# A change to a kernel

A Trainium2 kernel in raw Bass. Each change is traced through the code before it is run; then its result is given, and at the end why.

## The inputs

The reference program's inputs, by name, type and shape:

~~~text
x: float32 [8192, 64]
adj: int32 [8192, 8192]
L0_gnn_W: float32 [2, 64, 64]
L0_gnn_lin_w: float32 [2, 128, 32]
L0_gnn_lin_b: float32 [2, 32]
L0_gnn_attn: float32 [2, 32, 1]
L0_gnn_mlp_w: float32 [192, 64]
L0_gnn_mlp_b: float32 [64]
L1_gnn_weight: float32 [128, 64]
L1_gnn_bias: float32 [64]
~~~

## The kernel

This version passes the check below. Parts that the changes do not touch are left out, as marked.

~~~python
import concourse.bass as bass
from concourse import mybir
from contextlib import ExitStack
FP32 = mybir.dt.float32
BF16 = mybir.dt.bfloat16
FP16 = mybir.dt.float16
FP8 = mybir.dt.float8e3
U16 = mybir.dt.uint16
I32 = mybir.dt.int32
U32 = mybir.dt.uint32
U8 = mybir.dt.uint8
ALU = mybir.AluOpType
ACT = mybir.ActivationFunctionType
AX = mybir.AxisListType
RMAX = bass.bass_isa.ReduceOp.max
P = 128
N = 8192
C = 64
CE = C + 1
HID = 32
T = N // P
# ... lines 22 to 25 left out
NCH = N // CHJ
# ... lines 27 to 29 left out
IT = RG // P
NG = N // RG
# ... lines 32 to 38 left out
MC = 2 * C + 1
HC = 2 * C + 2
NW = 3 * HC + C
# ... lines 42 to 51 left out
KB = 1024
# ... lines 53 to 59 left out
        self.eng, self.sem, self.k = eng, sem, 0
# ... lines 61 to 64 left out
    def mark(self, ins):
        self.k += 1
        ins.then_inc(self.sem, 1)
    def sync(self):
        self.eng.wait_ge(self.sem, self.k)
def gnn_program(nc, x, adj, w, lin_w, lin_b, attn, mlp_w, mlp_b, w1, bias1, out):
    ctx = ExitStack()
    with ctx:
        def sb(name, shape, dt):
            return ctx.enter_context(nc.sbuf_tensor(name, shape, dt))
        def sem(name):
            return ctx.enter_context(nc.semaphore(name))
# ... lines 77 to 83 left out
        hw = sb("hw", [P, T, CE], FP32)
# ... lines 85 to 113 left out
        wcat = sb("wcat", [P, 4 * HC], FP32)
        w16 = sb("w16", [P, 2, 4 * HC], FP16)
        wmx = sb("wmx", [P, 2, 2], FP32)
        mxr = sb("mxr", [2, 1], FP32)
        diag = sb("diag", [2, 2], FP32)
        ones2 = sb("ones2", [2, P], FP32)
        identf = sb("identf", [P, P], FP32)
# ... lines 121 to 128 left out
        bank = [ctx.enter_context(nc.psum_tensor(f"bank{i}", [P, 512], FP32)) for i in range(8)]
# ... lines 130 to 138 left out
        m0 = [at(78 * KB + 2 * ((k + 2) % 8) * KB, 2 * KB, FP32).rearrange("p (t c) -> p t c", c=C) for k in range(NG)]
# ... lines 140 to 165 left out
        acc_on = [bank[it // 2][:, (it % 2) * WC:(it % 2 + 1) * WC] for it in range(IT)]
        acc_off = [bank[4 + it // 3][:, (it % 3) * WF:(it % 3 + 1) * WF] for it in range(IT)]
        acc_m = [[bank[3 * h + it // 3][:, (it % 3) * MC:(it % 3 + 1) * MC] for it in range(IT)] for h in range(2)]
        tpb = bank[7]
        winv, ysc, yinv = wsc[:, 5:6], wsc[:, 6:7], wsc[:, 7:8]
# ... lines 171 to 194 left out
        mx_t, mx_d, mx_b = sem("max_transposed"), sem("max_diagonal"), sem("max_spread")
# ... lines 196 to 199 left out
        tT, hT_r, mm_done, mm_out, mm_v, d_r = (sem("h_transposed"), sem("ht_ready"), sem("products"), sem("products_taken"),
                                                sem("products_taken_by_vector"), sem("v_u_ready"))
        u_r, bv_r, w_first = sem("u_ready"), sem("v_scaled"), sem("first_tiles_split")
# ... lines 203 to 206 left out
        w_on, w_off, sch, w_y = sem("on_side_split"), sem("off_side_split"), sem("split_chain"), sem("y_split")
        sp_a, sp_h, sp_b, sp_m = sem("split_scaled"), sem("split_high"), sem("split_rest"), sem("split_middle")
        hs_r, mw_p, mw_r = sem("h_sum"), sem("mean_product"), sem("mean_ready")
        sgn, on_r, off_r, on_done, off_done = sem("ramps"), sem("on_ready"), sem("off_ready"), sem("on_used"), sem("off_used")
        on_sum, off_sum = sem("on_sums_done"), sem("off_sums_done")
        on_out = [sem(f"on_sums_taken{l}") for l in range(2)]
        off_out = [sem(f"off_sums_taken{l}") for l in range(2)]
        adj_in = [sem(f"adj_loaded{i}") for i in range(NA)]
        c_st = [sem(f"codes_stored{i}") for i in range(NP)]
        coded, pairs_r, packed_r, tp_done, p_in = sem("coded"), sem("pairs_packed"), sem("packed"), sem("codes_transposed"), sem("codes_taken")
        c_in = [sem(f"codes_loaded{i}") for i in range(NP)]
        red, ech, mn_r, ex_r = sem("sums_added"), sem("row_chain"), sem("exp_arg"), sem("exp_done")
        joined = sem("sums_joined")
        clip, at_r = sem("exp_arg_clipped"), sem("rows_divided")
        hg_in = [sem(f"h0_loaded{i}") for i in range(2)]
        xg_in = [sem(f"m0_m1_loaded{i}") for i in range(2)]
        xi_in = [sem(f"x_again_loaded{i}") for i in range(2)]
        g_cat, g_tT, g_hT, g_mm, g_x2, xm_r = sem("h2_split"), sem("h2_transposed"), sem("h2t_ready"), sem("h2_product"), sem("x2_ready"), sem("x_m0_m1_added")
        q_cat, q_tT, q_hT, q_mm, q_out = sem("h3_split"), sem("h3_transposed"), sem("h3t_ready"), sem("h3_products"), sem("h3_products_taken")
        lch, base_r = sem("norm_chain"), sem("base_ready")
        ys_a, ys_h, xy_r, n3_r, hi3_r, hi2_r = (sem("last_y_scaled"), sem("last_y_high"), sem("last_x_and_y"), sem("last_rows_normal"),
                                                sem("last_h3_high"), sem("last_h2_high"))
        base_st = [sem(f"base_stored{i}") for i in range(3)]
        mixed, eq, used, summed, taken, mch = sem("mixed"), sem("equal_one"), sem("eq_used"), sem("mean_sums_done"), sem("mean_sums_taken"), sem("mean_chain")
        bs_in = [sem(f"base_loaded{i}") for i in range(2)]
        o_r, o_st = sem("out_ready"), [sem(f"out_stored{i}") for i in range(2)]
# ... lines 233 to 239 left out
        with nc.Block() as block:
            @block.sync
            def _(sp):
                for k in range(4):
                    sp.dma_start(pairs(xq[k]), x_v[k]).then_inc(x_in[k], 16)
                for hf in range(2):
                    sp.dma_start(wcat[C * hf:C * (hf + 1), 0:2 * HC].rearrange("c (l x) -> c l x", x=HC)[:, :, 0:C],
# ... lines 247 to 275 left out
            def _(pool):
                nc.gpsimd.memset(identf[:, :], 0.0).then_inc(const, 1)
                nc.gpsimd.memset(ones2[:, :], 1.0).then_inc(const, 1)
                nc.gpsimd.memset(hw[:, :, C:CE], 1.0).then_inc(const, 1)
                nc.gpsimd.memset(meanw[:, C:CE], 1.0).then_inc(const, 1)
                nc.gpsimd.memset(wcat[:, 2 * HC + C:2 * HC + C + 2], 0.0).then_inc(const, 1)
# ... lines 282 to 285 left out
                nc.gpsimd.affine_select(out=identf[:, :], in_=identf[:, :], compare_op=ALU.not_equal, fill=1.0,
                                        base=0, pattern=[[-1, P]], channel_multiplier=1).then_inc(const, 1)
                pool.wait_ge(const, 6 + QC)
                nc.gpsimd.tensor_copy(identb[:, :], identf[:, :]).then_inc(const, 1)
                nc.gpsimd.tensor_copy(identh[:, :], identf[:, :]).then_inc(const, 1)
                def store_u(X):
                    k = X % NG
                    pool.wait_ge(u_r, 2 * NG + X + 1)
# ... lines 294 to 304 left out
                    l, g = G // NG, G % NG
                    pool.dma_start(ub[G % 2][:, :], u_d[l, g * RG:(g + 1) * RG].partition_broadcast(P)).then_inc(ub_in[G % 2], 16)
                def load_h0(E):
                    pool.wait_ge(h0_st, 16 * 4)
                    if E >= 2:
                        pool.wait_ge(h_r, h_done(E - 2))
                    pool.dma_start(hg[E % 2][:, :, :], dgrp(h0_d, E % NG)).then_inc(hg_in[E % 2], 16)
                for k in range(4):
                    pool.wait_ge(hn_r, k + 1)
                    pool.dma_start(h0_d.rearrange("p (t c) -> p t c", c=C)[:, quarter(k), :], hn[:, quarter(k), :]).then_inc(h0_st, 16)
                for k in range(NG):
                    if k == 4:
                        store_rows(0)
                    pool.wait_ge(mm_out, 3 * k + 3)
                    pool.dma_start(dgrp(m0_d, k), m0[k]).then_inc(m0_st[k], 16)
                    if k == 5:
                        load_u(0)
                        load_u(1)
                store_rows(1)
                for e in range(NG):
                    if e + 2 < NG:
                        load_u(e + 2)
                    if e == 0:
                        load_h0(0)
                        load_h0(1)
                    X = NG + e
                    store_u(X)
# ... lines 332 to 372 left out
            def _(act):
                def squares(k):
# ... lines 375 to 377 left out
                    nc.scalar.activation(hw[:, quarter(k), 0:C], hn[:, quarter(k), :], ACT.Square).then_inc(s_sq, 1)
                def high0(k):
                    act.wait_ge(hn_r, k + 1)
                    nc.scalar.activation(hcat0[:, quarter(k), 0:C], hn[:, quarter(k), :], ACT.Copy).then_inc(hi0_r, 1)
                def high(X):
# ... lines 383 to 385 left out
                    nc.scalar.activation(hcat[X % 2][:, :, 0:C], hb[X % 2][:, :, :], ACT.Copy, scale=hq[:, 0, 0:1]).then_inc(hi_r, 1)
                def high_half(X, h):
# ... lines 388 to 391 left out
                    nc.scalar.activation(hcat[X % 2][:, half, 0:C], hb[X % 2][:, half, :], ACT.Copy, scale=hq[:, 0, 0:1]).then_inc(hi_r, 1)
                def take_half(X, h, tb):
# ... lines 394 to 396 left out
                    nc.scalar.activation(hT[X % 2][:, 512 * h:512 * h + 512], tb[:, :].bitcast(FP16)[:, 512 * h:512 * h + 512], ACT.Copy,
                                         accum_out=hsum[:, X + h:X + h + 1]).then_inc(hT_r, 1)
                def take_ht(X, tb):
                    act.wait_ge(tT, X + 1)
                    if X >= 2:
                        act.wait_ge(mm_done, 3 * (X - 1))
                    nc.scalar.activation(hT[X % 2][:, :], tb[:, :].bitcast(FP16), ACT.Copy, accum_out=hsum[:, X:X + 1]).then_inc(hT_r, 1)
                def products(X, r, pb):
                    nt = min(3, IT - 3 * r)
                    t0 = IT * (X % NG) + 3 * r
                    pv = pb[:, 0:nt * HC].rearrange("p (t c) -> p t c", c=HC)
                    act.wait_ge(mm_done, 3 * X + r + 1)
                    if X < NG:
                        nc.scalar.activation(hw[:, t0:t0 + nt, 0:C], pv[:, :, 0:C], ACT.Copy, scale=winv)
                        nc.scalar.activation(m0[X][:, 3 * r:3 * r + nt, :], pv[:, :, C + 2:], ACT.Copy, scale=winv).then_inc(mm_out, 1)
                        return
                    if X >= NG + 2 and r == 0:
                        act.wait_ge(d_r, X - 1)
                        act.wait_ge(m_st[X % 2], 16 * ((X - NG) // 2))
                    if X < NG + 2 and r == 0:
                        act.wait_ge(u0_st[X % 2], 16)
                    if r == 0:
                        act.wait_ge(w_on, NCH)
                        act.wait_ge(w_off, NCH)
                    nc.scalar.activation(hw[:, t0:t0 + nt, 0:C], pv[:, :, 0:C], ACT.Copy, scale=hq[:, 0, 1:2])
                    nc.scalar.activation(stg[X % 2][:, 3 * r:3 * r + nt, :], pv[:, :, C:HC], ACT.Copy, scale=hq[:, 0, 1:2]).then_inc(mm_out, 1)
                def weight_exps(l):
                    act.wait_ge(ea, 2 * l + 1)
# ... lines 425 to 428 left out
                def ramps(l, n, q):
# ... lines 430 to 444 left out
                    for b in range(2):
                        t = c * TC + 2 * q + b
                        last = nc.scalar.activation(sv[:, b, :], ub[G % 2][:, :], ACT.Relu, bias=bigv[l][:, t:t + 1], scale=BIG)
                    last.then_inc(sgn, 1)
                def take_codes(n):
# ... lines 450 to 453 left out
                    nc.scalar.activation(pt[n % NP].bitcast(U16), tpb[:, :].bitcast(U16), ACT.Copy).then_inc(p_in, 1)
                def store_codes(n):
                    act.wait_ge(p_in, n + 1)
                    act.dma_start(codes_d[n], pt[n % NP]).then_inc(c_st[n % NP], 16)
                def scaled_sums(e):
# ... lines 459 to 461 left out
                    for it in range(IT):
# ... lines 463 to 465 left out
                        nc.scalar.activation(part5[:, it, 0:3, :], acc_on[it].rearrange("p (j c) -> p j c", c=CE), ACT.Copy,
                                             scale=rowf[:, t, 0:1]).then_inc(on_out[0], 1)
                    for it in range(IT):
# ... lines 469 to 471 left out
                        nc.scalar.activation(part5[:, it, 3:5, :], acc_off[it].rearrange("p (j c) -> p j c", c=CE), ACT.Copy,
                                             scale=rowf[:, t, 1:2]).then_inc(off_out[0], 1)
                def row_exp(E):
                    act.wait_ge(mn_r, E + 1)
                    if E < NG - 1:
                        for it in range(IT):
                            last = nc.scalar.activation(att[:, it, :], av[:, it, 0:C], ACT.Copy, scale=rd[:, it:it + 1])
                        last.then_inc(at_r, 1)
                        act.wait_ge(at_r, E + 1)
                        nc.scalar.activation(ee, att[:, :, :], ACT.Relu, scale=-1.0).then_inc(clip, 1)
                        act.wait_ge(clip, E + 1)
                    if E == 2 * NG - 1:
                        nc.scalar.activation(ee, att[:, :, :], ACT.Relu, scale=-1.0).then_inc(clip, 1)
                        act.wait_ge(clip, NG)
                    nc.scalar.activation(ee, ee, ACT.Exp, scale=-1.0 if E < NG - 1 or E == 2 * NG - 1 else 1.0).then_inc(ex_r, 1)
                def cast_high(l, c):
                    act.wait_ge(sp_a, 2 * nth(l, c))
                    nc.scalar.activation(wsplit[:, grp(c), 0:CE], av[:, :, :], ACT.Copy)
                    nc.scalar.activation(woff[:, grp(c), WO:WO + CE], po[:, :, :], ACT.Copy).then_inc(sp_h, 1)
                def cast_middle(l, c):
                    act.wait_ge(sp_b, nth(l, c))
                    nc.scalar.activation(wsplit[:, grp(c), CE:2 * CE], bb[:, :, :], ACT.Copy).then_inc(sp_m, 1)
                for hf in range(2):
                    rows = slice(C * hf, C * (hf + 1))
                    act.dma_start(wcat[rows, 0:3 * HC].rearrange("c (l x) -> c l x", x=HC)[:, :, C + 2:HC],
                                  mlp_w.rearrange("(l c) o -> c l o", c=C)).then_inc(wts, 16)
                    act.dma_start(wcat[rows, 2 * HC:2 * HC + C], w1[0:C, :]).then_inc(wts, 16)
                    act.dma_start(wcat[rows, 3 * HC:3 * HC + C], w1[C:2 * C, :]).then_inc(wts, 16)
# ... lines 500 to 505 left out
                for k in range(NG + 1):
                    if k < NG:
                        take_ht(k, bank[6 + k % 2])
                    if k >= 1:
                        for r in range(3):
                            products(k - 1, r, bank[3 * ((k - 1) % 2) + r])
# ... lines 512 to 553 left out
                take_half(X + 1, 1, bank[4])
                for r in range(3):
                    products(X + 1, r, bank[r])
# ... lines 557 to 569 left out
                def take_last_h3(e):
                    act.wait_ge(q_tT, e + 1)
                    act.wait_ge(q_mm, 2 * e)
                    nc.scalar.activation(hT[1][:, :], tpb[:, :].bitcast(FP16), ACT.Copy).then_inc(q_hT, 1)
                def take_last_h2(e):
                    act.wait_ge(g_tT, e + 1)
                    act.wait_ge(g_mm, e)
                    nc.scalar.activation(hT[0][:, :], tpb[:, :].bitcast(FP16), ACT.Copy).then_inc(g_hT, 1)
                def take_y(e, half, pb):
                    act.wait_ge(xy_r, 2 * (e - 5) + half + 1)
                    nc.scalar.activation(hw[:, IT * e + 4 * half:IT * e + 4 * half + 4, 0:C],
                                         pb[:, :].rearrange("p (t s c) -> p t s c", s=2, c=C)[:, :, 0, :], ACT.Copy, scale=winv).then_inc(q_out, 1)
                def cast_y(c):
                    act.wait_ge(ys_a, c - 4)
                    nc.scalar.activation(wf16[:, grp(c), 0:C], yb, ACT.Copy).then_inc(ys_h, 1)
                def high_last_h3(e):
                    act.wait_ge(n3_r, e - 5)
                    act.wait_ge(q_tT, e)
                    nc.scalar.activation(hcat[1][:, :, 0:C], cen, ACT.Copy).then_inc(hi3_r, 1)
                def high_last_h2(e):
                    act.wait_ge(h_r, h_done(NG + e))
                    act.wait_ge(g_tT, e)
                    nc.scalar.activation(hcat[0][:, :, 0:C], hb[(NG + e) % 2][:, :, :], ACT.Copy, scale=hq[:, 1, 0:1]).then_inc(hi2_r, 1)
# ... lines 593 to 601 left out
                take_y(6, 1, bank[6])
# ... lines 603 to 607 left out
                take_y(7, 1, bank[6])
# ... lines 609 to 619 left out
            def _(dve):
# ... lines 621 to 625 left out
                wc = Chain(dve, wch)
# ... lines 627 to 641 left out
                def centre(k):
                    dve.wait_ge(x_in[k], 16)
                    lc.mark(nc.vector.tensor_reduce(ln0[:, 0, quarter(k)], xq[k], AX.X, ALU.add))
# ... lines 645 to 647 left out
                def variance(k):
                    dve.wait_ge(s_sq, k + 1)
                    lc.mark(nc.vector.tensor_reduce(ln0[:, 1, quarter(k)], hw[:, quarter(k), 0:C], AX.X, ALU.add))
# ... lines 651 to 668 left out
                def columns_0(k, r):
                    nt = min(3, IT - 3 * r)
                    t0 = IT * k + 3 * r
                    pv = bank[3 * (k % 2) + r][:, 0:nt * HC].rearrange("p (t c) -> p t c", c=HC)
                    dve.wait_ge(mm_out, 3 * k + r + 1)
                    nc.vector.tensor_scalar(vu[:, :, t0:t0 + nt].rearrange("p s t -> p t s"), pv[:, :, C:C + 2], winv, None,
                                            ALU.mult).then_inc(u_r, 1)
                def u_rows(h, pb):
                    dve.wait_ge(ur_p, h + 1)
                    nc.vector.tensor_copy(urow[h], pb[0:16, 0:256]).then_inc(ur_r, 1)
                def largest_0(k):
                    dve.wait_ge(mm_out, 3 * k + 3)
                    nc.vector.tensor_reduce(pmx[:, 1, k:k + 1], hw[:, grp(k), 0:C], AX.XY, ALU.max, apply_absolute_value=True).then_inc(d_r, 1)
                def biased_0():
                    dve.wait_ge(u_r, 3 * NG)
                    nc.vector.tensor_scalar(bigv[0][:, :], vu[:, 0, :], cb[:, 0:1], BIG, ALU.add, ALU.mult).then_inc(bv_r, 1)
                def columns_out(X):
                    k = X % NG
                    s = stg[X % 2]
                    dve.wait_ge(mm_out, 3 * X + 3)
                    bc.sync()
                    nc.vector.tensor_copy(vu[:, :, grp(k)].rearrange("p s t -> p t s"), s[:, :, 0:2]).then_inc(u_r, 1)
                    bc.mark(nc.vector.tensor_scalar(bigv[1][:, grp(k)], s[:, :, 0], cb[:, 1:2], BIG, ALU.add, ALU.mult))
                    bc.sync()
                    nc.vector.tensor_reduce(pmx[:, 1, k:k + 1], hw[:, grp(k), 0:C], AX.XY, ALU.max, apply_absolute_value=True).then_inc(d_r, 1)
                def columns_last(X, r):
                    t0, nt = 3 * r, min(3, IT - 3 * r)
                    ts = slice(IT * (X % NG) + t0, IT * (X % NG) + t0 + nt)
                    s = stg[X % 2][:, t0:t0 + nt, :]
                    dve.wait_ge(mm_out, 3 * X + r + 1)
                    bc.sync()
                    last = nc.vector.tensor_copy(vu[:, :, ts].rearrange("p s t -> p t s"), s[:, :, 0:2])
                    if r == 2:
                        last.then_inc(u_r, 1)
# ... lines 703 to 705 left out
                    last = nc.vector.tensor_reduce(pmx[:, 1, X % NG + r:X % NG + r + 1], hw[:, ts, 0:C], AX.XY, ALU.max, apply_absolute_value=True)
# ... lines 707 to 711 left out
                def attention_vectors():
                    dve.wait_ge(wts_a, NWA)
                    wc.mark(nc.vector.tensor_tensor(lbp, lbb, atb, ALU.mult))
                    wc.mark(nc.vector.tensor_tensor(linp, lin, atb[0:C, :, :].unsqueeze(2).to_broadcast([C, 2, 2, HID]), ALU.mult))
                    wc.sync()
                    wc.mark(nc.vector.tensor_reduce(cb[:, :], lbp, AX.X, ALU.add))
                    nc.vector.tensor_reduce(la[:, :, :], linp, AX.X, ALU.add).then_inc(la_s, 1)
                def w_turned():
                    dve.wait_ge(wt_p, 1)
                    nc.vector.tensor_copy(wtd, bank[0][0:C, 0:2 * P].rearrange("p (l c) -> p l c", l=2)).then_inc(wt_s, 1)
                def weight_parts():
                    dve.wait_ge(wa_p, 1)
                    dve.wait_ge(wts, NWT)
                    wc.sync()
                    wc.mark(nc.vector.tensor_copy(wcat[:, 0:2 * HC].rearrange("c (l x) -> c l x", x=HC)[:, :, C:C + 2],
                                                  bank[1][:, 0:4].rearrange("p (l k) -> p l k", k=2)))
                    wc.sync()
                    dve.wait_ge(const, 8 + QC)
                    nc.vector.tensor_reduce(wmx[:, 0, 0:1], wcat[:, 0:NW], AX.X, ALU.max, apply_absolute_value=True).then_inc(wx_r, 1)
                    nc.vector.tensor_reduce(wmx[:, 0, 1:2], wcat[:, 2 * HC:2 * HC + C], AX.X, ALU.max,
                                            apply_absolute_value=True).then_inc(wx_r, 1)
                def max_row(n):
                    dve.wait_ge(mx_t, n + 1)
                    wc.mark(nc.vector.tensor_reduce(mxr[:, :], bank[3][0:2, 0:P], AX.X, ALU.max))
                    wc.sync()
                    nc.vector.tensor_scalar(diag[:, :], identf[0:2, 0:2], mxr[:, 0:1], None, ALU.mult).then_inc(mx_d, 1)
                def max_out(n, dst):
                    dve.wait_ge(mx_b, n + 1)
                    wc.mark(nc.vector.tensor_copy(dst, bank[3][:, P:P + 2]))
                    wc.sync()
                def weights_split():
                    wq = Chain(dve, wqs)
                    wq.step(nc.vector.tensor_scalar(wsc[:, 0:2], wmx[:, 1, :], 1e-30, None, ALU.max))
                    wq.step(nc.vector.tensor_scalar(wsc[:, 0:2].bitcast(U32), wsc[:, 0:2].bitcast(U32), 0x7F800000, None, ALU.bitwise_and))
                    wq.step(nc.vector.reciprocal(wsc[:, 2:4], wsc[:, 0:2]))
                    wq.mark(nc.vector.tensor_scalar(wsc[:, 4:5], wsc[:, 2:3], WTOP, None, ALU.mult))
                    wq.mark(nc.vector.tensor_scalar(wsc[:, 5:6], wsc[:, 0:1], 1.0 / WTOP, None, ALU.mult))
                    wq.mark(nc.vector.tensor_scalar(wsc[:, 6:7], wsc[:, 3:4], YTOP, None, ALU.mult))
                    wq.mark(nc.vector.tensor_scalar(wsc[:, 7:8], wsc[:, 1:2], 1.0 / YTOP, None, ALU.mult))
                    wq.sync()
                    wq.step(nc.vector.tensor_scalar(wcat[:, 0:NW], wcat[:, 0:NW], wsc[:, 4:5], None, ALU.mult))
                    wq.step(nc.vector.tensor_copy(w16[:, 0, 0:NW], wcat[:, 0:NW]))
                    wq.mark(nc.vector.tensor_scalar(ymul[:, :], fac[:, :], ysc, None, ALU.mult))
                    nc.vector.tensor_tensor(w16[:, 1, 0:NW], wcat[:, 0:NW], w16[:, 0, 0:NW], ALU.subtract).then_inc(w_ready, 1)
                def max_parts(l):
                    dve.wait_ge(u_r, 3 * NG + NG * l)
                    dve.wait_ge(d_r, NG * (l + 1))
                    nc.vector.tensor_reduce(hmx[:, 0, 0:1], vu[:, 0, :], AX.X, ALU.max).then_inc(vm, 1)
                    nc.vector.tensor_reduce(hmx[:, 0, 1:2], pmx[:, 1, 0:NG + 2 * l], AX.X, ALU.max).then_inc(vm, 1)
# ... lines 761 to 782 left out
                def row_args(l):
# ... lines 784 to 790 left out
                    bc.mark(nc.vector.tensor_scalar(hq[:, l, 1:2], hq[:, l, 1:2], winv, None, ALU.mult))
# ... lines 792 to 801 left out
                def split_first(l):
# ... lines 803 to 816 left out
                    sc.mark(nc.vector.tensor_tensor(full, hw[:, 0:2, :], on, ALU.mult))
                    sc.mark(nc.vector.tensor_tensor(small, hw[:, 0:2, :], off, ALU.mult))
# ... lines 819 to 827 left out
                def split(l, c):
# ... lines 829 to 837 left out
                    sc.mark(nc.vector.tensor_tensor(full, hw[:, ts, :], expv[:, ts, 0:1].to_broadcast([P, n, CE]), ALU.mult))
                    sc.mark(nc.vector.tensor_tensor(small, hw[:, ts, :], expv[:, ts, 1:2].to_broadcast([P, n, CE]), ALU.mult))
# ... lines 840 to 848 left out
                def split_scaled(l, c):
                    dve.wait_ge(w_on, NCH * l + c)
                    dve.wait_ge(w_off, NCH * l + c)
                    nc.vector.tensor_tensor(av[:, :, :], hw[:, grp(c), :], expv[:, grp(c), 0:1].to_broadcast([P, IT, CE]), ALU.mult).then_inc(sp_a, 1)
                    nc.vector.tensor_tensor(po[:, :, :], hw[:, grp(c), :], expv[:, grp(c), 1:2].to_broadcast([P, IT, CE]), ALU.mult).then_inc(sp_a, 1)
# ... lines 854 to 862 left out
                def on_mask(l, n, q):
                    U = LU * l + 4 * n + q
                    dve.wait_ge(sgn, U + 1)
                    on = w32(onb[U % NS])
                    nc.vector.scalar_tensor_tensor(on, on, word(BITS[q]), w32(pt[(NT * l + n) % NP]), ALU.bitwise_and,
                                                   ALU.bitwise_and).then_inc(on_r, 1)
                def off_mask(l, n, q):
                    U = LU * l + 4 * n + q
                    if U >= NO:
                        dve.wait_ge(off_done, U - NO + 1)
                    else:
                        dve.wait_ge(m0_st[U], 16)
                    dve.wait_ge(on_r, U + 1)
                    nc.vector.scalar_tensor_tensor(w32(offb[U % NO]), w32(pt[(NT * l + n) % NP]), word(BITS[q]), w32(onb[U % NS]),
                                                   ALU.bitwise_and, ALU.bitwise_xor).then_inc(off_r, 1)
# ... lines 878 to 885 left out
                def convert(n, h):
                    m = 2 * n + h
                    dve.wait_ge(adj_in[m % NA], 16 * (m // NA + 1))
                    if n > 0:
                        dve.wait_ge(packed_r, n)
                    nc.vector.tensor_scalar(code[:, 4 * h:4 * h + 4, :], adjb[m % NA], 1.375, 3.0, ALU.mult, ALU.min).then_inc(coded, 1)
                cq = w32(code.rearrange("p t j -> p (t j)")).rearrange("p (t h s w) -> p t h s w", t=IT, h=2, s=2)
                pk = w32(packed).rearrange("p (t k) -> p t k", t=IT)
                def pack_pairs(n):
                    dve.wait_ge(coded, 2 * n + 2)
                    nc.vector.scalar_tensor_tensor(cq[:, :, :, 0, :], cq[:, :, :, 1, :], 2, cq[:, :, :, 0, :], ALU.logical_shift_left,
                                                   ALU.bitwise_or).then_inc(pairs_r, 1)
                def pack(n):
                    dve.wait_ge(pairs_r, n + 1)
                    if n > 0:
                        dve.wait_ge(tp_done, n)
                    nc.vector.scalar_tensor_tensor(pk, cq[:, :, 1, 0, :], 4, cq[:, :, 0, 0, :], ALU.logical_shift_left,
                                                   ALU.bitwise_or).then_inc(packed_r, 1)
                def h_sums(l):
                    dve.wait_ge(hT_r, NG * (l + 1) + l)
                    bc.sync()
                    bc.mark(nc.vector.tensor_reduce(hs[:, :], hsum[:, NG * l:NG * (l + 1) + l], AX.X, ALU.add))
# ... lines 908 to 910 left out
                def mean_out(l):
                    dve.wait_ge(mw_p, l + 1)
                    ec.sync()
                    nc.vector.tensor_scalar(meanw[:, 0:C], tpb[:, 0:C], hq[:, 0, 1:2] if l else winv, 1.0 / N, ALU.mult, ALU.mult).then_inc(mw_r, 1)
                def weight_sums(e):
# ... lines 916 to 918 left out
                    nc.vector.tensor_reduce(ln[:, 4, :], part5[:, :, :, C], AX.X, ALU.add).then_inc(red, 1)
# ... lines 920 to 934 left out
                def sums_out(E):
# ... lines 936 to 940 left out
                    for i in range(4):
                        dve.wait_ge(on_sum, 4 * E + i + 1)
                        nc.vector.tensor_reduce(rsum[:, 2 * i:2 * i + 2, 0, :], bank[i][:, 0:2 * WC].rearrange(
                            "p (t j c) -> p t c j", t=2, j=3), AX.X, ALU.add).then_inc(on_out[l], 1)
                    for i in range(3):
                        nt = min(3, IT - 3 * i)
                        dve.wait_ge(off_sum, 3 * E + i + 1)
                        nc.vector.tensor_reduce(rsum[:, 3 * i:3 * i + nt, 1, :], bank[4 + i][:, 0:nt * WF].rearrange(
                            "p (t j c) -> p t c j", t=nt, j=2), AX.X, ALU.add).then_inc(off_out[l], 1)
# ... lines 950 to 1024 left out
                convert(0, 0)
                for k in range(NG):
                    if k == 4:
                        u_rows(0, bank[2])
                    for r in range(3):
                        columns_0(k, r)
                    if k > 0:
                        largest_0(k - 1)
                    if k == 1:
                        convert(0, 1)
                    if k == 2:
                        pack_pairs(0)
                        pack(0)
                    if k == 3:
                        convert(1, 0)
                    if k == 5:
                        convert(1, 1)
                    if k == 6:
                        pack_pairs(1)
                u_rows(1, bank[2])
                biased_0()
                largest_0(NG - 1)
                max_parts(0)
                max_row(1)
                pack(1)
                max_out(1, hmx[:, 1, :])
                scales(0)
                convert(2, 0)
                weight_scales(0)
                split_first(0)
                split(0, 0)
                row_args(0)
                convert(2, 1)
                pack_pairs(2)
                pack(2)
                for n in range(NT):
                    g, r = n // NCH, n % NCH
                    ahead = n + 3 < NT
                    dve.wait_ge(p_in, n + 1)
                    if n + 1 < NCH:
                        split_scaled(0, n + 1)
                    on_mask(0, n, 0)
                    on_mask(0, n, 1)
                    off_mask(0, n, 0)
                    if g > 0 and r == 2:
                        take_joined(g - 1)
                    if n + 1 < NCH:
                        split_rest(0, n + 1)
                    if ahead:
                        convert(n + 3, 0)
                    off_mask(0, n, 1)
                    if g > 0 and r == 1:
                        weight_sums(g - 1)
                    if g > 0 and r == 3:
                        elu(g - 1)
                    if n == 1:
                        h_sums(0)
                    if n == 2:
                        row_factors(0)
                        mean_out(0)
                    on_mask(0, n, 2)
                    if ahead:
                        convert(n + 3, 1)
# ... lines 1088 to 1093 left out
                    off_mask(0, n, 2)
                    on_mask(0, n, 3)
                    if ahead:
                        pack_pairs(n + 3)
                    off_mask(0, n, 3)
                    if ahead:
                        pack(n + 3)
# ... lines 1101 to 1108 left out
                on_mask(1, 0, 0)
                on_mask(1, 0, 1)
                off_mask(1, 0, 0)
                off_mask(1, 0, 1)
# ... lines 1113 to 1126 left out
                on_mask(1, 0, 2)
                low_half(NG + e, 1)
                off_mask(1, 0, 2)
                on_mask(1, 0, 3)
                off_mask(1, 0, 3)
# ... lines 1132 to 1175 left out
                def means(e):
                    dve.wait_ge(g_x2, e + 1)
                    lc.sync()
                    lc.mark(nc.vector.tensor_reduce(ln[:, 0, :], x2b[e % 3], AX.X, ALU.add))
# ... lines 1180 to 1189 left out
                def variances(e):
                    lc.sync()
                    lc.mark(nc.vector.tensor_reduce(ln[:, 1, :], sq, AX.X, ALU.add))
# ... lines 1193 to 1219 left out
                def y_and_base(e, half, pb):
                    pv = pb[:, :].rearrange("p (t s c) -> p t s c", s=2, c=C)
# ... lines 1222 to 1226 left out
                    lc.mark(nc.vector.tensor_scalar(hw[:, IT * e + 4 * half:IT * e + 4 * half + 4, 0:C], pv[:, :, 0, :], winv, None, ALU.mult))
                    nc.vector.scalar_tensor_tensor(x2b[e % 3][:, hs4, :], pv[:, :, 1, :], winv, x2b[e % 3][:, hs4, :],
                                                   ALU.mult, ALU.add).then_inc(q_out, 1)
                def x_and_y(e, half, pb):
                    pv = pb[:, :].rearrange("p (t s c) -> p t s c", s=2, c=C)
                    hs4 = slice(4 * half, 4 * half + 4)
                    dve.wait_ge(q_mm, 2 * e + half + 1)
                    nc.vector.scalar_tensor_tensor(x2b[e % 3][:, hs4, :], pv[:, :, 1, :], winv, x2b[e % 3][:, hs4, :],
# ... lines 1235 to 1246 left out
                def split_y(c):
# ... lines 1248 to 1252 left out
                    mc.step(nc.vector.tensor_tensor(yb, hw[:, grp(c), 0:C], wide(ymul[:, grp(c)]), ALU.mult))
                    mc.step(nc.vector.tensor_copy(wf16[:, grp(c), 0:C], yb))
                    nc.vector.tensor_tensor(wf16[:, grp(c), C:2 * C], yb, wf16[:, grp(c), 0:C], ALU.subtract).then_inc(w_y, 1)
                def scaled_y(c):
# ... lines 1257 to 1260 left out
                    nc.vector.tensor_tensor(yb, hw[:, grp(c), 0:C], wide(ymul[:, grp(c)]), ALU.mult).then_inc(ys_a, 1)
# ... lines 1262 to 1264 left out
                for n in range(NT):
                    g, r = n // NCH, n % NCH
                    if n > 0:
# ... lines 1268 to 1270 left out
                        on_mask(1, n, 0)
                        on_mask(1, n, 1)
                        off_mask(1, n, 0)
                        off_mask(1, n, 1)
# ... lines 1275 to 1305 left out
                    if n > 0:
                        on_mask(1, n, 2)
                        on_mask(1, n, 3)
# ... lines 1309 to 1327 left out
                    if n > 0:
                        off_mask(1, n, 2)
                        off_mask(1, n, 3)
# ... lines 1331 to 1375 left out
                def pick(i, q):
# ... lines 1377 to 1383 left out
                    if i < NX:
                        g, c = MORDER[i]
                        src = eqs[g * NCH + c]
                        dve.wait_ge(mixed, g * NCH + c + 1)
                    else:
                        src = xb[i % 2]
                        dve.wait_ge(mixed, i + 1)
                    nc.vector.tensor_scalar(w32(onb[V % NS]), w32(src), word(BITS[q]), None, ALU.bitwise_and).then_inc(eq, 1)
# ... lines 1392 to 1427 left out
                x_and_y(6, 1, bank[6])
# ... lines 1429 to 1451 left out
                x_and_y(7, 1, bank[6])
# ... lines 1453 to 1460 left out
                def mean_sums(g):
# ... lines 1462 to 1465 left out
                    if g == NG - 1:
                        ec.sync()
                        mc.sync()
                        for k in range(3):
                            ts = slice(3 * k, min(3 * k + 3, IT))
                            nt = ts.stop - ts.start
                            dve.wait_ge(summed, 3 * g + k + 1)
                            pv = bank[3 * (g % 2) + k][:, 0:nt * MC].rearrange("p (t c) -> p t c", c=MC)
                            mc.mark(nc.vector.reciprocal(rd[:, ts], pv[:, :, 2 * C]))
                            mc.mark(nc.vector.tensor_reduce(av[:, ts, 0:C], pv[:, :, 0:2 * C].rearrange("p t (j c) -> p t c j", j=2), AX.X, ALU.add))
                            mc.sync()
                            mc.mark(nc.vector.tensor_tensor(av[:, ts, 0:C], av[:, ts, 0:C], rd[:, ts].unsqueeze(2).to_broadcast([P, nt, C]), ALU.mult))
# ... lines 1478 to 1480 left out
                    for k in range(3):
                        nt = min(3, IT - 3 * k)
                        t0 = 3 * k
                        dve.wait_ge(summed, 3 * g + k + 1)
                        pv = bank[3 * (g % 2) + k][:, 0:nt * MC].rearrange("p (t c) -> p t c", c=MC)
# ... lines 1486 to 1488 left out
                        mc.mark(nc.vector.reciprocal(rd[:, t0:t0 + nt], pv[:, :, 2 * C]))
                        nc.vector.tensor_reduce(av[:, t0:t0 + nt, 0:C], pv[:, :, 0:2 * C].rearrange("p t (j c) -> p t c j", j=2),
                                                AX.X, ALU.add).then_inc(taken, 1)
# ... lines 1492 to 1505 left out
            def _(pe):
# ... lines 1507 to 1511 left out
                def turn(src, tb, done):
                    for it in range(IT):
                        last = nc.tensor.transpose(tb[:, :].bitcast(FP16)[:, it * P:(it + 1) * P], src[:, it, :], identh[:, :])
                    last.then_inc(done, 1)
                def multiply(ht, tiles, pb, width, rhs, done):
                    for k, it in enumerate(tiles):
                        for j in range(2):
                            last = nc.tensor.matmul(pb[:, k * width:(k + 1) * width], ht[:, it * P:(it + 1) * P], rhs(j),
                                                    start=(k == 0 and j == 0), stop=(j == 1), skip_group_check=True)
                    last.then_inc(done, 1)
                def wide_rhs(l):
                    return lambda j: w16[:, j, HC * l:HC * (l + 1)]
                def mlp_rhs(j):
                    return w16[:, j, 2 * HC + C + 2:3 * HC]
                def y_rhs(j):
                    return w16[:, j, 2 * HC:4 * HC].rearrange("k (a x) -> k a x", a=2)[:, :, 0:C]
# ... lines 1528 to 1534 left out
                def multiply_h(X, r, pb):
                    pe.wait_ge(hT_r, X + 1)
                    multiply(hT[X % 2], range(3 * r, min(3 * r + 3, IT)), pb, HC, wide_rhs(X // NG), mm_done)
                def turn_u(h, pb):
                    pe.wait_ge(u_r, 12 * h + 12)
                    for side in range(2):
                        last = nc.tensor.transpose(pb[0:16, 0:256].rearrange("s (p b) -> s b p", b=2)[:, side, :],
                                                   vu[:, 1, 32 * h:32 * h + 32].rearrange("p (s b) -> p b s", b=2)[:, side, :], identf[:, :])
                    last.then_inc(ur_p, 1)
                def transpose_codes(n):
                    pe.wait_ge(packed_r, n + 1)
                    if n > 0:
                        pe.wait_ge(p_in, n)
                    claim_b7()
                    src = packed.bitcast(BF16).rearrange("p (t k) -> p t k", t=IT)
                    for it in range(IT):
                        last = nc.tensor.transpose(tpb[:, :].bitcast(BF16)[:, it * P:(it + 1) * P], src[:, it, :], identb[:, :])
                    last.then_inc(tp_done, 1)
                def mean_product(l):
                    pe.wait_ge(hs_r, l + 1)
                    nc.tensor.matmul(tpb[:, 0:C], hsb, wcat[:, HC * l:HC * l + C], start=True, stop=True).then_inc(mw_p, 1)
                    b7.append((mw_r, l + 1))
                def join(e, js):
# ... lines 1558 to 1560 left out
                    for j in js:
                        last = nc.tensor.matmul(tpb[:, :], identf[:, :], part5[:, :, j, 0:C], start=(j == 0), stop=(j == 4))
# ... lines 1563 to 1577 left out
                        return
                    k = G - 1
                    if k < NG - 1:
                        n_on, n_off = IT * k + it + 2, IT * k + min(it + 3, IT)
                    elif k == NG - 1:
                        n_on, n_off = IT * k + it // 2 + 1, IT * k + it // 3 + 1
                    else:
                        n_on, n_off = 4 * (k - NG) + it // 2 + 1, 3 * (k - NG) + it // 3 + 1
                    pe.wait_ge(on_out[k // NG], n_on) if on else pe.wait_ge(off_out[k // NG], n_off)
                def unit(l, n, q):
                    g, c = n // NCH, n % NCH
                    U, G = LU * l + 4 * n + q, NG * l + g
                    first = c == 0 and q == 0
                    if n == 0 and q == 0:
                        pe.wait_ge(w_first, 2 * l + 2)
                        pe.wait_ge(ur_r, 2)
                    if (n == 0 and q == 1) or (0 < n < NCH and q == 0):
                        pe.wait_ge(w_on, NCH * l + c + 1)
                        pe.wait_ge(w_off, NCH * l + c + 1)
                    pe.wait_ge(on_r, U + 1)
                    for it in range(IT):
                        if first and it % 2 == 0:
                            banks_free(G, it, True)
                        for b in range(2):
                            last = on_matmul(l, n, q, it, b)
                            if first and G > 0 and it == 0 and b == 0:
                                last.then_inc(off_done, 2)
                    last.then_inc(on_done, 1)
# ... lines 1606 to 1612 left out
                def last_units(l, n):
# ... lines 1614 to 1618 left out
                                last = on_matmul(l, n, q, it, b)
                        if it % 2 == 1:
                            last.then_inc(on_sum, 1)
                    pe.wait_ge(off_r, U + 4)
                    for it in range(IT):
                        for q in (2, 3):
                            for b in range(2):
                                last = off_matmul(l, n, q, it, b)
                                if it == 0 and q == 2 and b == 0:
                                    last.then_inc(on_done, 2)
                        if it in (2, 5, 7):
                            last.then_inc(off_sum, 1)
                def spread_max(n, src):
                    nc.tensor.transpose(bank[3][0:2, 0:P], src, identf[:, :]).then_inc(mx_t, 1)
                    pe.wait_ge(mx_d, n + 1)
                    nc.tensor.matmul(bank[3][:, P:P + 2], ones2[:, :], diag[:, :], start=True, stop=True).then_inc(mx_b, 1)
                pe.wait_ge(wts_a, NWA)
                pe.wait_ge(const, 6 + QC)
                for l in range(2):
                    last = nc.tensor.transpose(bank[0][0:C, P * l:P * (l + 1)], wcat[:, HC * l:HC * l + C], identf[:, :])
                last.then_inc(wt_p, 1)
                pe.wait_ge(la_s, 1)
                pe.wait_ge(wt_s, 1)
                for l in range(2):
                    last = nc.tensor.matmul(bank[1][:, 2 * l:2 * l + 2], wtd[:, l, :], la[:, l, :], start=True, stop=True)
                last.then_inc(wa_p, 1)
                pe.wait_ge(wx_r, 2)
                spread_max(0, wmx[:, 0, :])
                pe.wait_ge(const, 8 + QC)
                for k in range(NG + 1):
                    if k < NG:
                        if k >= 2:
                            pe.wait_ge(hT_r, k - 1)
                        transpose_h(k, bank[6 + k % 2])
                    if k == 1:
                        pe.wait_ge(w_ready, 1)
                    if k == 5:
                        turn_u(0, bank[2])
                    if k >= 1:
                        for r in range(3):
                            if k >= 3:
                                pe.wait_ge(mm_out, 3 * (k - 3) + r + 1)
                                pe.wait_ge(u_r, 3 * (k - 3) + r + 1)
                            if k == 5 and r == 2:
                                pe.wait_ge(ur_r, 1)
                            multiply_h(k - 1, r, bank[3 * ((k - 1) % 2) + r])
                b7.append((hT_r, NG))
                pe.wait_ge(mm_out, 3 * NG)
                turn_u(1, bank[2])
                transpose_codes(0)
                pe.wait_ge(vm, 2)
                spread_max(1, hmx[:, 0, :])
                transpose_codes(1)
                for n in range(NT):
                    g, r = n // NCH, n % NCH
                    if n + 2 < NT and not (g > 0 and r == 2):
                        transpose_codes(n + 2)
                    unit(0, n, 0)
                    if n + 2 < NT and g > 0 and r == 2:
                        transpose_codes(n + 2)
                    unit(0, n, 1)
                    if n == 1 or (g > 0 and (r == 1 or r >= 5)) or (g > 1 and r == 0):
                        pe.wait_ge(p_in, min(n + 3, NT))
# ... lines 1682 to 1684 left out
                    if g > 0 and r == 5:
                        transpose_h(NG + g - 1, tpb)
                        b7.append((hT_r, NG + g))
                    if g > 0 and r >= 6:
                        X = NG + g - 1
                        multiply_h(X, r - 6, tpb)
                        b7.append((mm_out, 3 * X + r - 5))
                    if g > 1 and r == 0:
                        X = NG + g - 2
                        multiply_h(X, 2, tpb)
                        b7.append((mm_out, 3 * X + 3))
# ... lines 1696 to 1708 left out
                b7.append((mm_out, 3 * X + 3))
                claim_b7()
                for h in range(2):
                    pe.wait_ge(cat_r, NG + h)
                    for k in range(4):
                        last = nc.tensor.transpose((tpb, bank[4])[h][:, :].bitcast(FP16)[:, (4 * h + k) * P:(4 * h + k + 1) * P],
                                                   hcat[1][:, 4 * h + k, :], identh[:, :])
                    last.then_inc(tT, 1)
                for r in range(3):
                    if r == 1:
                        pe.wait_ge(hT_r, 2 * NG + 1)
                    multiply_h(X + 1, r, bank[r])
                b7.append((hT_r, 2 * NG))
                pe.wait_ge(mm_out, 6 * NG)
# ... lines 1723 to 1736 left out
                def multiply_h3(e, half, pb):
                    pe.wait_ge(q_hT, e + 1)
                    multiply(hT[1], range(4 * half, 4 * half + 4), pb, 2 * C, y_rhs, q_mm)
                    if pb is tpb:
# ... lines 1741 to 1810 left out
                multiply_h3(6, 1, bank[6])
# ... lines 1812 to 1826 left out
                multiply_h3(7, 1, bank[6])
# ... lines 1828 to 1858 left out
~~~

## The check

Each version is built for the chip and then run in the instruction-level simulator with its race detector on. The run must end, and the outputs must be finite and agree with the reference within bounds. A version can fail by a data race, a semaphore race, a deadlock, NaN or inf, wrong values, a read of memory that it has not written, or a refusal by the build. The simulator fills memory that was never written with NaN and refuses most reads of bytes that still belong to an earlier tile.

## Change 1, to the kernel above

~~~diff
--- before.py
+++ after.py
@@ -217,6 +217,7 @@
         c_in = [sem(f"codes_loaded{i}") for i in range(NP)]
         red, ech, mn_r, ex_r = sem("sums_added"), sem("row_chain"), sem("exp_arg"), sem("exp_done")
         joined = sem("sums_joined")
+        m0_r = sem("m0_taken")
         clip, at_r = sem("exp_arg_clipped"), sem("rows_divided")
         hg_in = [sem(f"h0_loaded{i}") for i in range(2)]
         xg_in = [sem(f"m0_m1_loaded{i}") for i in range(2)]
@@ -315,7 +316,12 @@
                 for k in range(NG):
                     if k == 4:
                         store_rows(0)
-                    pool.wait_ge(mm_out, 3 * k + 3)
+                    for r in range(3):
+                        nt = min(3, IT - 3 * r)
+                        pv = bank[3 * (k % 2) + r][:, 0:nt * HC].rearrange("p (t c) -> p t c", c=HC)
+                        pool.wait_ge(u_r, 3 * k + r + 1)
+                        nc.gpsimd.tensor_scalar(m0[k][:, 3 * r:3 * r + nt, :], pv[:, :, C + 2:], winv, None, ALU.mult).then_inc(m0_r, 1)
+                    pool.wait_ge(m0_r, 3 * k + 3)
                     pool.dma_start(dgrp(m0_d, k), m0[k]).then_inc(m0_st[k], 16)
                     if k == 5:
                         load_u(0)
@@ -407,8 +413,7 @@
                     pv = pb[:, 0:nt * HC].rearrange("p (t c) -> p t c", c=HC)
                     act.wait_ge(mm_done, 3 * X + r + 1)
                     if X < NG:
-                        nc.scalar.activation(hw[:, t0:t0 + nt, 0:C], pv[:, :, 0:C], ACT.Copy, scale=winv)
-                        nc.scalar.activation(m0[X][:, 3 * r:3 * r + nt, :], pv[:, :, C + 2:], ACT.Copy, scale=winv).then_inc(mm_out, 1)
+                        nc.scalar.activation(hw[:, t0:t0 + nt, 0:C], pv[:, :, 0:C], ACT.Copy, scale=winv).then_inc(mm_out, 1)
                         return
                     if X >= NG + 2 and r == 0:
                         act.wait_ge(d_r, X - 1)
@@ -732,12 +737,12 @@
                                             apply_absolute_value=True).then_inc(wx_r, 1)
                 def max_row(n):
                     dve.wait_ge(mx_t, n + 1)
-                    wc.mark(nc.vector.tensor_reduce(mxr[:, :], bank[3][0:2, 0:P], AX.X, ALU.max))
+                    wc.mark(nc.vector.tensor_reduce(mxr[:, :], bank[6 if n == 1 else 3][0:2, 2 * P:3 * P], AX.X, ALU.max))
                     wc.sync()
                     nc.vector.tensor_scalar(diag[:, :], identf[0:2, 0:2], mxr[:, 0:1], None, ALU.mult).then_inc(mx_d, 1)
                 def max_out(n, dst):
                     dve.wait_ge(mx_b, n + 1)
-                    wc.mark(nc.vector.tensor_copy(dst, bank[3][:, P:P + 2]))
+                    wc.mark(nc.vector.tensor_copy(dst, bank[6 if n == 1 else 3][:, 3 * P:3 * P + 2]))
                     wc.sync()
                 def weights_split():
                     wq = Chain(dve, wqs)
@@ -1041,7 +1046,7 @@
                         convert(1, 1)
                     if k == 6:
                         pack_pairs(1)
-                u_rows(1, bank[2])
+                u_rows(1, bank[6])
                 biased_0()
                 largest_0(NG - 1)
                 max_parts(0)
@@ -1589,6 +1594,9 @@
                     U, G = LU * l + 4 * n + q, NG * l + g
                     first = c == 0 and q == 0
                     if n == 0 and q == 0:
+                        if l == 0:
+                            pe.wait_ge(mm_out, 3 * NG)
+                            pe.wait_ge(m0_r, 3 * NG)
                         pe.wait_ge(w_first, 2 * l + 2)
                         pe.wait_ge(ur_r, 2)
                     if (n == 0 and q == 1) or (0 < n < NCH and q == 0):
@@ -1629,9 +1637,10 @@
                         if it in (2, 5, 7):
                             last.then_inc(off_sum, 1)
                 def spread_max(n, src):
-                    nc.tensor.transpose(bank[3][0:2, 0:P], src, identf[:, :]).then_inc(mx_t, 1)
+                    pb = bank[6 if n == 1 else 3]
+                    nc.tensor.transpose(pb[0:2, 2 * P:3 * P], src, identf[:, :]).then_inc(mx_t, 1)
                     pe.wait_ge(mx_d, n + 1)
-                    nc.tensor.matmul(bank[3][:, P:P + 2], ones2[:, :], diag[:, :], start=True, stop=True).then_inc(mx_b, 1)
+                    nc.tensor.matmul(pb[:, 3 * P:3 * P + 2], ones2[:, :], diag[:, :], start=True, stop=True).then_inc(mx_b, 1)
                 pe.wait_ge(wts_a, NWA)
                 pe.wait_ge(const, 6 + QC)
                 for l in range(2):
@@ -1659,12 +1668,13 @@
                             if k >= 3:
                                 pe.wait_ge(mm_out, 3 * (k - 3) + r + 1)
                                 pe.wait_ge(u_r, 3 * (k - 3) + r + 1)
+                                pe.wait_ge(m0_r, 3 * (k - 3) + r + 1)
                             if k == 5 and r == 2:
                                 pe.wait_ge(ur_r, 1)
                             multiply_h(k - 1, r, bank[3 * ((k - 1) % 2) + r])
                 b7.append((hT_r, NG))
-                pe.wait_ge(mm_out, 3 * NG)
-                turn_u(1, bank[2])
+                pe.wait_ge(hT_r, NG - 1)
+                turn_u(1, bank[6])
                 transpose_codes(0)
                 pe.wait_ge(vm, 2)
                 spread_max(1, hmx[:, 0, :])
~~~

### Trace

**Step 1. The hunks, in order.**
- Hunk 1 adds semaphore `m0_r` ("m0_taken").
- Hunk 2, pool queue: the wait on `mm_out` is replaced by three rounds of `pool.wait_ge(u_r, ...)` plus `nc.gpsimd.tensor_scalar` from `bank[3 * (k % 2) + r]` into `m0[k]`, each incrementing `m0_r`. A wait on `m0_r` precedes the store to `m0_d`.
- Hunk 3, scalar queue: the `m0[X]` activation is removed and `mm_out` moves onto the `hw` activation.
- Hunk 4, vector queue: `max_row` and `max_out` read bank 6 (n == 1) or bank 3 (any other n), at columns 256:384 and 384:386.
- Hunk 5: `u_rows(1, bank[6])` replaces `bank[2]`.
- Hunk 6: `unit` for l == 0, n == 0, q == 0 waits `mm_out` 24 and `m0_r` 24.
- Hunk 7: `spread_max` writes the same new places.
- Hunk 8: the product loop also waits `m0_r`; `turn_u(1, ...)` moves to bank 6, with `hT_r >= NG - 1` replacing `mm_out >= 3 * NG`.

**Step 2. Constants.** `take_half` and the four-tile halves show IT = 8, so RG = 1024 and NG = 8192/1024 = 8. HC = 2·64 + 2 = 130, so three tiles take 390 fp32 columns of a 512-column bank. For k = 0, banks 0, 1 and 2 hold 3, 3 and 2 tiles. For k = 1 they are banks 3, 4 and 5, and for k = 7 again 3, 4 and 5.

**Step 3. The new pool instruction, its operands.** The line is `nc.gpsimd.tensor_scalar(m0[k][:, 3 * r:3 * r + nt, :], pv[:, :, C + 2:], winv, None, ALU.mult)`.
- Output for k = 0, r = 0: `m0[0][:, 0:3, :]`, shape [128, 3, 64], made by `at(...)` with 2 KiB per partition. It is the target of DMAs, so it lies in SBUF.
- Scalar: `winv = wsc[:, 5:6]`, a [128, 1] column that vector instructions write.
- Input: `pv = bank[0][:, 0:390]` rearranged to "p t c", columns 66:130 of each tile, shape [128, 3, 64]. Shapes match.
- Question: in which memory does that input lie? `bank = [ctx.enter_context(nc.psum_tensor(f"bank{i}", [P, 512], FP32)) ...]`, so it lies in PSUM.

The Trainium skill's page on PSUM states that GpSimd has neither a read nor a write port to PSUM, and that an instruction of that engine with a PSUM operand fails the back end's verifier with "GPSIMD Instructions cannot access PSUM". The GPSIMD reference says the same of the engine. No condition guards the instruction: it is emitted for every k in 0..7 and r in 0..2, 24 times. Each has this illegal input, so the suspicion becomes a fault met at the build. The passing pool lines that are printed use SBUF only (`identf`, `hw`, `wcat`, `hn`), so no printed line sets a precedent the other way.

**Step 4. Ordering of that read, were it allowed.** `columns_0(k, r)` waits `mm_out >= 3k + r + 1` and increments `u_r` once; for k = 0, r = 0 this gives 1, for k = 4, r = 1 it gives 14, for k = 7, r = 2 it gives 24. The pool waits for exactly these values. The product in the bank is then complete, and both the `hw` activation and the vector column read have finished. `winv` is ready too, since `columns_0` takes it as an operand before that increment. The reading order closes.

**Step 5. Bank reuse by the product loop.** Loop trip k writes group k - 1 into `bank[3 * ((k - 1) % 2) + r]`, last used by group k - 3. At k = 3, r = 0 the PE waits `mm_out`, `u_r` and `m0_r` at 1; at k = 8, r = 2 it waits for 18. All three readers of the old group are covered.

**Step 6. Could the new wait form a cycle?** The pool stops at k == 4 in `store_rows(0)`, whose body is left out; it presumably needs the first u row. By then `m0_r` is 12. The PE needs `m0_r` 6 at its k = 4 and calls `turn_u(0, bank[2])` at k = 5 before asking for 9. `turn_u` needs `u_r` 12, which groups 0 to 3 give. `u_rows(0)` follows on the vector queue at its k == 4. No cycle appears in the printed lines.

**Step 7. The shortened scalar path.** `mm_out` still rises once per (X, r), to 24 after group 7. `largest_0(k)` waits `3 * k + 3` and reads `hw`, which is still written before the increment. The `m0` store used `mm_out`; it now follows `m0_r >= 3k + 3`, incremented by the writers themselves. `off_mask` keeps `m0_st[U]` before reuse of the aliased bytes.

**Step 8. Bank 6 for the second u turn.** `take_ht(k, bank[6 + k % 2])` uses bank 6 for k = 0, 2, 4, 6. Each call increments `hT_r` once, so `hT_r >= 7` means the k = 6 read is complete. Group 7 uses bank 7. `turn_u(1)` then writes rows 0:16, columns 0:256, and its own wait is `u_r >= 24`. `u_rows(1)` reads the same 0:256 after `ur_p >= 2`. This holds.

**Step 9. The maximum in bank 6.** The transpose takes 2P:3P = 256:384 and the matmul 384:386, both inside 512. Does the transpose meet the vector read by `u_rows(1)`? `pe.wait_ge(vm, 2)` precedes it, and `vm` comes from `max_parts(0)`, behind `u_rows(1)` on the vector's strict FIFO. `max_row` waits `mx_t` 2 and `max_out` waits `mx_b` 2. For n = 0, bank 3 is used before any product there, and `w_ready` at k == 1 comes after `wmx` is taken.

**Step 10. First units.** The accumulators cover banks 0 to 6. The new waits `mm_out` 24 and `m0_r` 24 cover banks 0 to 5; `w_first` follows a split placed after `max_out(1)`, which covers bank 6. The product loop's last waits reach only 18, so these two additions are what protects banks 0 to 5. They suffice.

**Step 11. Weighing.** Semaphore counts, bank reuse and the moved maximum hold as far as the printed lines go. One fault remains, independent of any schedule: 24 GpSimd instructions take a PSUM operand. It is met at the build, before any simulated access. The forecast is a refusal by the build.

Verdict before the run: the build refuses it (chance of passing: 2 in 100).

### Result

The version was refused by the build.

~~~text
ValueError: I-586 (InstTensorScalarPtr): ins[0], tensor 'bank0', is in PSUM, which the Pool engine (nc.gpsimd) cannot read or write, and the compiler refuses it. Issue this instruction on nc.vector or nc.scalar, or give it a tensor in SBUF
  line 1866, in kernel: gnn_program(nc, *args, o)
  line 276, in gnn_program: @block.gpsimd
  line 323, in _: nc.gpsimd.tensor_scalar(m0[k][:, 3 * r:3 * r + nt, :], pv[:, :, C + 2:], winv, None, ALU.mult).then_inc(m0_r, 1)
~~~

## Trying a fix

Step 3 found it: ins[0] of the `InstTensorScalarPtr` at line 323 is `pv`, a view of `bank0` in PSUM, read by `nc.gpsimd`. The m0 product belongs in `columns_0`, on the vector queue: the scalar queue stays relieved, and `u_r` also covers the read before `turn_u(0, bank[2])`.

~~~diff
--- before.py
+++ after.py
@@ -317,9 +317,4 @@
                     if k == 4:
                         store_rows(0)
-                    for r in range(3):
-                        nt = min(3, IT - 3 * r)
-                        pv = bank[3 * (k % 2) + r][:, 0:nt * HC].rearrange("p (t c) -> p t c", c=HC)
-                        pool.wait_ge(u_r, 3 * k + r + 1)
-                        nc.gpsimd.tensor_scalar(m0[k][:, 3 * r:3 * r + nt, :], pv[:, :, C + 2:], winv, None, ALU.mult).then_inc(m0_r, 1)
                     pool.wait_ge(m0_r, 3 * k + 3)
                     pool.dma_start(dgrp(m0_d, k), m0[k]).then_inc(m0_st[k], 16)
@@ -677,4 +672,5 @@
                     pv = bank[3 * (k % 2) + r][:, 0:nt * HC].rearrange("p (t c) -> p t c", c=HC)
                     dve.wait_ge(mm_out, 3 * k + r + 1)
+                    nc.vector.tensor_scalar(m0[k][:, 3 * r:3 * r + nt, :], pv[:, :, C + 2:], winv, None, ALU.mult).then_inc(m0_r, 1)
                     nc.vector.tensor_scalar(vu[:, :, t0:t0 + nt].rearrange("p s t -> p t s"), pv[:, :, C:C + 2], winv, None,
                                             ALU.mult).then_inc(u_r, 1)
~~~

The vector engine may read PSUM, and `columns_0` already reads the same bank and `winv` there. `m0_r` still reaches 24, three per group, and the store waits for it. The new instruction adds no wait, and its `m0_r` increment stands directly ahead of the `u_r` increment, for which the PE already waits at the same counts, so no cycle arises. Bank 2 is released by `u_r` 12, which follows group 2's m0 read in the queue. The remaining risk is an aliasing use of the `m0` bytes in left-out lines; the `mm_out` wait likely carries its ordering over. Chance of passing: 88 in 100.

The patched version passed the check.

The run shows that the VectorE form builds, and the simulator met no race or deadlock with the 24 relocated products; it was not run on a chip. The try left open how left-out lines use the `m0` bytes. The check passed with them, but the printed lines do not show that ordering in full. The patch cures the fault. It gives up Pool as the engine for m0 and puts 24 more instructions on the vector queue. The scalar queue, behind the `hw` activation, was another place. The smaller hunks, such as the move to bank 6, passed together and none is proven alone.

## Why change 1 failed

The Trainium skill's page on PSUM decides the case: GpSimd can neither read nor write PSUM, and a GpSimd instruction with a PSUM operand is refused, whatever waits surround it. Before the change, `nc.scalar.activation(m0[X][:, 3 * r:3 * r + nt, :], pv[:, :, C + 2:], ...)` made this read, and ScalarE may read PSUM. The build refuses the failing version, so no program exists and nothing reaches a chip.

The trace in hindsight. The forecast of a refusal was right, and step 3 decided it. Step 3 is false in a side remark: in `pool.dma_start(dgrp(m0_d, k), m0[k])` the tile `m0[k]` is the source of the DMA, not its target. That it lies in SBUF still holds, since a DMA can neither read nor write PSUM. Step 10 is false in "these two additions are what protects banks 0 to 5". The `mm_out` 24 wait adds nothing: the PE already passes `pe.wait_ge(vm, 2)`, `max_parts(0)` behind it waits `d_r` at 8, and `largest_0(7)` waits `mm_out` at 24. Only the `m0_r` 24 wait added cover, for the Pool reads.

Step 11 is false where it says that bank reuse holds in the printed lines; step 5 looked only at the products. At k = 5 `turn_u(0, bank[2])` writes columns 0:256 of bank 2 behind `u_r` 12, while the PE has waited `m0_r` only to 6. The Pool read of group 2 in that bank raises `m0_r` to 9, and no printed wait orders it before that write. The patched version closes this too: `columns_0` issues each m0 product ahead of its `u_r` increment on the same queue, so `u_r` 12 covers it.

Step 6 rested on the left-out body of `store_rows(0)`, and step 9 on the left-out call place of the weight split. The refusal settles operand legality alone. The passing run tests the ordering of the patched version, not the Pool form that steps 4 to 10 traced.

To carry over. When work is moved to GpSimd, trace each operand of the new instruction back to its allocation before studying waits. A view of a `psum_tensor` makes the instruction illegal there, however well it is ordered.
